# A change to a kernel

A Trainium2 kernel in Tile. Each change is traced through the code before it is run; then its result is given, and at the end why.

## The kernel

This version passes the check below.

~~~python
from contextlib import ExitStack
import concourse.bass as bass
import concourse.tile as tile
from concourse import mybir
from concourse.masks import make_identity
from concourse._compat import with_exitstack
F32 = mybir.dt.float32
AF = mybir.ActivationFunctionType
ALU = mybir.AluOpType
AX = mybir.AxisListType
PSUM = bass.MemoryType.PSUM
P = 128
H = 8
HF = 16
EPS = 1e-5
TINY = 1e-24
class InOrder:
    def __init__(self, tc, engine):
        self._tc, self._engine = tc, engine
    def __getattr__(self, name):
        method = getattr(self._engine, name)
        return lambda *args, **kw: self._tc.keep_in_program_order(method(*args, **kw))
@with_exitstack
def gated_block_kernel(
    ctx: ExitStack,
    tc: tile.TileContext,
    x: bass.AP,
    cx: bass.AP,
    g_xattn: bass.AP,
    g_ffn: bass.AP,
    ln_g: bass.AP,
    ln_b: bass.AP,
    w_in: bass.AP,
    wp_w1: bass.AP,
    wp_b1: bass.AP,
    wp_ln_g: bass.AP,
    wp_ln_b: bass.AP,
    wp_w2: bass.AP,
    wp_b2: bass.AP,
    w_out: bass.AP,
    b_out: bass.AP,
    Wq: bass.AP,
    Wk: bass.AP,
    Wv: bass.AP,
    Wo: bass.AP,
    Wff: bass.AP,
    out: bass.AP,
):
    nc = tc.nc
    B, S, D = x.shape
    M = cx.shape[1]
    NT = S // P
    NTOK = B * S
    NCTX = B * M
    GB = 4
    HD = H * P
    const = ctx.enter_context(tc.tile_pool(name="const", bufs=1))
    pa = ctx.enter_context(tc.tile_pool(name="pa", bufs=2))
    sw = ctx.enter_context(tc.tile_pool(name="sw", bufs=1))
    dram = ctx.enter_context(tc.tile_pool(name="dram", bufs=2, space=bass.MemoryType.DRAM))
    ps = ctx.enter_context(tc.tile_pool(name="ps", bufs=3, space=PSUM))
    ps_s = ctx.enter_context(tc.tile_pool(name="ps_s", bufs=2, space=PSUM))
    ps_z = ctx.enter_context(tc.tile_pool(name="ps_z", bufs=1, space=PSUM))
    pe, act, dve, pool = (
        InOrder(tc, e) for e in (nc.tensor, nc.scalar, nc.vector, nc.gpsimd)
    )
    x_v = x.rearrange("b (p t) d -> p b t d", t=NT)
    o_v = out.rearrange("b (p t) d -> p b t d", t=NT)
    c_v = cx.rearrange("b m d -> (b m) d")
    ident = const.tile([P, P], F32, name="ident")
    make_identity(nc, ident)
    ones = const.tile([P, P], F32, name="ones")
    dve.memset(ones, 1.0)
    nhalf = const.tile([P, 16], F32, name="nhalf")
    dve.memset(nhalf, -0.5)
    nquart = const.tile([P, H], F32, name="nquart")
    dve.memset(nquart, -0.25)
    phalf = const.tile([H, 1], F32, name="phalf")
    dve.memset(phalf, 0.5)
    gcol = const.tile([P, 2], F32, name="gcol")
    bcol = const.tile([P, 2], F32, name="bcol")
    with nc.allow_non_contiguous_dma(reason="256 values, once"):
        act.dma_start(out=gcol, in_=ln_g.rearrange("(c p) -> p c", p=P))
        act.dma_start(out=bcol, in_=ln_b.rearrange("(c p) -> p c", p=P))
    gates = const.tile([P, 2], F32, name="gates")
    act.dma_start(out=gates[:, 0:1], in_=g_xattn.partition_broadcast(P))
    act.dma_start(out=gates[:, 1:2], in_=g_ffn.partition_broadcast(P))
    winT = const.tile([P, 2, HD], F32, name="winT")
    woutT = const.tile([P, H, D], F32, name="woutT")
    ffw = {}
    for name in ("q", "k", "v"):
        ffw[name] = const.tile([P, 2, D], F32, name=f"w_{name}")
    w_of = const.tile([P, 2, 2 * D], F32, name="w_of")
    kT_all = const.tile([P, 2, NCTX], F32, name="kT_all")
    mv_x = const.tile([P, B * NT, 2], F32, name="mv_x")
    rstd_x = const.tile([P, B * NT], F32, name="rstd_x")
    nmr_x = const.tile([P, B * NT], F32, name="nmr_x")
    aw = const.tile([P, 2, H], F32, name="aw")
    tg = const.tile([P, 2], F32, name="tg")
    def rsqrt_of(r, v):
        rows, n = v.shape
        pool.tensor_tensor(r, v, nhalf[0:rows, 0:n], ALU.pow)
    def rsqrt(src, v, n, tag, rows=P, least=None):
        r = src.tile([rows, n], F32, tag=tag, name=tag)
        if least is None:
            pool.tensor_scalar(r, v, EPS, None, ALU.add)
        else:
            pool.tensor_scalar(r, v, least, None, ALU.max)
        rsqrt_of(r, r)
        return r
    def mm_tile():
        return ps.tile([P, 512], F32, tag="mm", name="mm")
    def head_stats(src, rows, n, tag):
        st = pa.tile([rows, n, 6], F32, tag=f"{tag}st", name=f"{tag}st")
        for i in range(n):
            dve.bn_stats(st[:, i, :], src(i))
        t = pa.tile([rows, 4, n], F32, tag=f"{tag}t", name=f"{tag}t")
        s, d, m2, n2 = (t[:, i, :] for i in range(4))
        dve.tensor_tensor(s, st[:, :, 1], st[:, :, 4], ALU.add)
        dve.tensor_tensor(d, st[:, :, 1], st[:, :, 4], ALU.subtract)
        dve.tensor_tensor(m2, st[:, :, 2], st[:, :, 5], ALU.add)
        dve.scalar_tensor_tensor(d, d, P / 4.0, d, ALU.mult, ALU.mult)
        dve.scalar_tensor_tensor(s, s, P / 4.0, s, ALU.mult, ALU.mult)
        dve.tensor_tensor(m2, m2, d, ALU.add)
        dve.tensor_tensor(n2, m2, s, ALU.add)
        dve.tensor_scalar(d, m2, P - 1.0, None, ALU.add)
        dve.reciprocal(d, d)
        return m2, n2, d
    def transpose_in(src):
        pt = mm_tile()
        for t in range(NT):
            for c in range(2):
                pe.transpose(
                    pt[:, c * S + t * P : c * S + (t + 1) * P],
                    src[:, t, c * P : (c + 1) * P],
                    ident,
                )
        return pt
    fvx = []
    nrx = const.tile([P, 4, 2 * H], F32, name="nrx")
    kept = [{} for _ in range(B)]
    given = set()
    def run(b, stage, *which):
        key = (b, stage.__name__, which)
        if key not in given:
            given.add(key)
            stage(b, *which)
    def load_x(b):
        xt = pa.tile([P, NT, D], F32, tag="x", name="x", bufs=8)
        nc.sync.dma_start(out=xt, in_=x_v[:, b])
        return xt
    def load_queries(b):
        kept[b]["x"] = load_x(b)
    def norm_inputs(b):
        xn = sw.tile([P, NT, D], F32, tag="wf_n", name="xn")
        for t in range(NT):
            i = b * NT + t
            pool.tensor_scalar(
                xn[:, t, :], kept[b]["x"][:, t, :], mv_x[:, i, 0:1], rstd_x[:, i : i + 1],
                ALU.subtract, ALU.mult,
            )
        kept[b]["xn"] = xn
    def transpose_inputs(b):
        k = kept[b]
        pt = transpose_in(k["xn"])
        xT = pa.tile([P, 2, S], F32, tag="xTc", name="xTc", bufs=1)
        for c in range(2):
            dve.tensor_scalar(
                xT[:, c, :], pt[:, c * S : (c + 1) * S], gcol[:, c : c + 1],
                bcol[:, c : c + 1], ALU.mult, ALU.add,
            )
        k["xTc"] = xT
    def halves_due(b):
        def least(b):
            return 2 * ((min(b, B - 1) * M + M - 1) // P + 1)
        return max(least(b), (least(b) + least(b + 1) + 1) // 2) if b >= 0 else 0
    def key_features(b):
        for half in range(halves_due(b - 1), halves_due(b)):
            i, hh = half // 2, half % 2
            rows = min(P, NCTX - i * P)
            if not fvx:
                for tag in ("wA", "wB"):
                    t = sw.tile([P, 2, HD], F32, tag=tag, name="fvx")
                    fvx.extend(t[:, j, :] for j in range(2))
            fv = fvx[i % 4][0:rows]
            pf = mm_tile()
            for c in range(2):
                pe.matmul(
                    pf[0:rows, :], lhsT=kT_all[:, c, i * P : i * P + rows],
                    rhs=winT[:, c, hh * 512 : (hh + 1) * 512],
                    start=(c == 0), stop=(c == 1),
                )
            act.copy(fv[:, hh * 512 : (hh + 1) * 512], pf[0:rows, :])
    def measure_keys(b):
        for i in range(halves_due(b - 1) // 2, halves_due(b) // 2):
            rows = min(P, NCTX - i * P)
            fv = fvx[i % 4][0:rows]
            nr = nrx[0:rows, i % 4, :]
            m2, n2, rt = head_stats(lambda h: fv[:, h * P : (h + 1) * P], rows, H, "k")
            pool.tensor_tensor(nr[:, 0:H], n2, nquart[0:rows], ALU.pow)
            dve.scalar_tensor_tensor(nr[:, H : 2 * H], m2, P - 1.0, rt, ALU.min, ALU.mult)
    def align_keys(b):
        k = kept[b]
        k["fv"] = sw.tile([P, 4, D], F32, tag="ct", name="fv", bufs=2).rearrange(
            "p a d -> p (a d)"
        )[0:M]
        k["nr"] = pa.tile([M, 2 * H], F32, tag="nr", name="nr")
        at = 0
        while at < M:
            i, row = divmod(b * M + at, P)
            n = min(P - row, M - at)
            nc.sync.dma_start(out=k["fv"][at : at + n], in_=fvx[i % 4][row : row + n])
            nc.sync.dma_start(out=k["nr"][at : at + n], in_=nrx[row : row + n, i % 4, :])
            at += n
    MA = 64
    MR = M - MA
    SL = MA + 32
    def weigh_keys(b):
        k = kept[b]
        k["dk"] = pa.tile([M, H // 2, 2, SL], F32, tag="dk", name="dk", bufs=1)
        pool.tensor_tensor(k["nr"], k["nr"], aw[0:M].rearrange("p w h -> p (w h)"), ALU.mult)
    def scale_keys(b):
        k = kept[b]
        dve.tensor_tensor(
            k["dk"],
            eyes.unsqueeze(1).to_broadcast([M, H // 2, 2, SL]),
            k["nr"][:, 0:H].rearrange("m (g i) -> m g i", i=2).unsqueeze(3).to_broadcast(
                [M, H // 2, 2, SL]
            ),
            ALU.mult,
        )
        for i in range(2):
            dve.tensor_copy(
                k["dk"][:, :, i, M + 16 * i], k["nr"][:, H + i : 2 * H : 2]
            )
    def transpose_keys(b, hh):
        k = kept[b]
        if hh == 0:
            k["fvT"] = pa.tile([P, H, SL], F32, tag="fvT", name="fvT", bufs=2)
        pt = mm_tile()
        for i in range(4):
            h = hh * 4 + i
            pe.matmul(
                pt[:, i * SL : (i + 1) * SL], lhsT=k["fv"][:, h * P : (h + 1) * P],
                rhs=k["dk"][:, h // 2, h % 2, :], start=True, stop=True,
            )
        out = k["fvT"][:, hh * 4 : hh * 4 + 4, :].rearrange("p h m -> p (h m)")
        (act.copy if hh == 0 else dve.tensor_copy)(out, pt[:, 0 : 4 * SL])
    def paired(pt, k, pair, rhs):
        for c in range(2):
            for i in range(2):
                h = 4 * pair + 2 * c + i
                pe.matmul(
                    pt[MA * i : MA * (i + 1), c * S : (c + 1) * S],
                    lhsT=k["fvT"][:, h, 0:MA], rhs=rhs(h), start=True, stop=True,
                )
    def key_outputs(b, pair):
        k = kept[b]
        if "vw" not in k:
            k["vw"] = pa.tile([P, 5, D], F32, tag="vw", name="vw", bufs=2)
        pg = mm_tile()
        if pair < 2:
            paired(pg, k, pair, lambda h: woutT[:, h, :])
            out = k["vw"][:, 2 * pair : 2 * pair + 2, :].rearrange("p g c -> p (g c)")
            (act.copy if pair == 0 else dve.tensor_copy)(out, pg)
            return
        for i in (1, 0):
            for j in range(4):
                n = 32 if i else MR + 1
                pe.matmul(
                    pg[32 * j : 32 * j + n, 0:D], lhsT=k["fvT"][:, 2 * j + i, MA : MA + n],
                    rhs=woutT[:, 2 * j + i, :], start=(i == 1), stop=(i == 0),
                )
        dve.tensor_tensor(k["vw"][:, 4, :], pg[:, 0:D], bias_t, ALU.add)
    def query_ratios(b):
        k = kept[b]
        k["s"] = pa.tile([P, 5, S], F32, tag="s", name="s", bufs=1)
        k["pr"] = mm_tile()
        for t in range(NT):
            pe.matmul(
                k["pr"][:, t * P : (t + 1) * P], lhsT=qrps[b % 2][t].rearrange("p h w -> p (h w)"),
                rhs=ident, start=(t == 0), stop=False,
            )
    def query_scores(b, pair):
        k = kept[b]
        if pair < 2:
            pg = mm_tile()
            paired(pg, k, pair, lambda h: k["fqT"][:, :, h, :])
            out = k["s"][:, 2 * pair : 2 * pair + 2, :].rearrange("p g q -> p (g q)")
            (act.copy if pair == 0 else dve.tensor_copy)(out, pg)
            return
        pg = k.pop("pr")
        for i in range(2):
            for j in range(4):
                n = MR + 16 * i
                pe.matmul(
                    pg[32 * j : 32 * j + n, 0:S], lhsT=k["fvT"][:, 2 * j + i, MA : MA + n],
                    rhs=k["fqT"][:, :, 2 * j + i, :], start=False, stop=(i == 1),
                )
        act.copy(k["s"][:, 4, :], pg[:, 0:S])
    def query_features(b, t, hh):
        k = kept[b]
        if hh == 0:
            k["fq", t] = pa.tile([P, HD], F32, tag="fq", name="fq", bufs=2)
        fq = k["fq", t]
        pf = mm_tile()
        for c in range(2):
            pe.matmul(
                pf, lhsT=k["xTc"][:, c, t * P : (t + 1) * P],
                rhs=winT[:, c, hh * 512 : (hh + 1) * 512],
                start=(c == 0), stop=(c == 1),
            )
        if hh == 0:
            act.copy(fq[:, 0:512], pf)
        else:
            dve.tensor_copy(fq[:, 512:1024], pf)
    def scale_queries(b, t):
        k = kept[b]
        fq = k["fq", t]
        m2, n2, rt = head_stats(lambda h: fq[:, h * P : (h + 1) * P], P, H, "q")
        rq = pa.tile([P, H], F32, tag="rq", name="rq")
        rsqrt_of(rq, n2)
        fq_h = fq.rearrange("p (h d) -> p h d", d=P)
        pool.tensor_tensor(
            fq_h, fq_h, rq.unsqueeze(2).to_broadcast([P, H, P]), ALU.mult
        )
        dve.scalar_tensor_tensor(
            qrps[b % 2][t][:, :, MR], m2, P - 1.0, rt, ALU.min, ALU.mult
        )
    def turn_queries(b, t):
        k = kept[b]
        if t == 0:
            k["fqT"] = pa.tile([P, S // 32, H, 32], F32, tag="fqT", name="fqT", bufs=1)
        if b < 2:
            for hh in range(2):
                pt = mm_tile()
                for i in range(4):
                    h = hh * 4 + i
                    pe.transpose(
                        pt[:, i * P : (i + 1) * P], k["fq", t][:, h * P : (h + 1) * P], ident
                    )
                (act.copy if hh == 0 else dve.tensor_copy)(
                    k["fqT"][:, 4 * t : 4 * t + 4, hh * 4 : hh * 4 + 4, :],
                    pt.rearrange("p (h i a) -> p i h a", h=4, a=32),
                )
            return
        fb = pa.tile([P, 4, H, 32], F32, tag="fb", name="fb", bufs=2)
        dve.transpose(
            fb.rearrange("p j h a -> p h j a"),
            k["fq", t].rearrange("p (h j a) -> p h j a", j=4, a=32),
        )
        fd = dram.tile([P, 4, H * 32], F32, tag="fd", name="fd")
        nc.sync.dma_start(out=fd, in_=fb.rearrange("p j h a -> p j (h a)"))
        for j in range(4):
            nc.sync.dma_start(
                out=k["fqT"][32 * j : 32 * j + 32, 4 * t : 4 * t + 4].rearrange(
                    "p i h a -> p i (h a)"
                ),
                in_=fd[:, j].rearrange("(i p) n -> p i n", p=32),
            )
    def attend(b, t):
        k = kept[b]
        po = mm_tile()
        for c in range(5):
            pe.matmul(
                po[:, 0:D], lhsT=k["s"][:, c, t * P : (t + 1) * P], rhs=k["vw"][:, c, :],
                start=(c == 0), stop=(c == 4),
            )
        dve.scalar_tensor_tensor(
            k["x"][:, t, :], po[:, 0:D], tg[:, 0:1], k["x"][:, t, :], ALU.mult, ALU.add
        )
    def ff_stats(b, t):
        k = kept[b]
        st = pa.tile([P, 6], F32, tag="st2", name="st2", bufs=4)
        mv = pa.tile([P, 2], F32, tag="mv2", name="mv2", bufs=4)
        dve.bn_stats(st, k["x"][:, t, :])
        dve.bn_aggr(mv, st)
        k["mv", t] = mv
        k["rs", t] = rsqrt(pa, mv[:, 1:2], 1, "rs2")
    def ff_norm(b, t):
        k = kept[b]
        if t == 0:
            k["xf"] = pa.tile([P, NT, D], F32, tag="xf", name="xf", bufs=1)
        dve.tensor_scalar(
            k["xf"][:, t, :], k["x"][:, t, :], k["mv", t][:, 0:1], k["rs", t][:, 0:1],
            ALU.subtract, ALU.mult,
        )
    def ff_transpose(b):
        k = kept[b]
        pt = transpose_in(k["xf"])
        xT = pa.tile([P, 2, S], F32, tag="xT", name="xT", bufs=1)
        act.copy(xT.rearrange("p c s -> p (c s)"), pt)
        k["xT"] = xT
    def ff_project(b, which):
        k = kept[b]
        xT = k["xT"]
        pp = mm_tile()
        for co in range(2):
            for c in range(2):
                pe.matmul(
                    pp[:, co * S : (co + 1) * S],
                    lhsT=ffw[which][:, c, co * P : (co + 1) * P],
                    rhs=xT[:, c, :],
                    start=(c == 0),
                    stop=(c == 1),
                )
        if which == "k":
            kT = pa.tile([P, 2, S], F32, tag="kTf", name="kTf", bufs=1)
            act.copy(kT.rearrange("p c s -> p (c s)"), pp)
            k["kTf"] = kT
        else:
            q2 = pa.tile([P, 2, 2, S], F32, tag="q2", name="q2", bufs=1)
            for i in range(2):
                act.mul(q2[:, i].rearrange("p c s -> p (c s)"), pp, par16[:, i : i + 1])
            k["q2"] = q2
    def ff_values(b):
        k = kept[b]
        pp = mm_tile()
        for t in range(NT):
            for c in range(2):
                pe.matmul(
                    pp[:, t * D : (t + 1) * D], lhsT=k["xT"][:, c, t * P : (t + 1) * P],
                    rhs=ffw["v"][:, c, :], start=(c == 0), stop=(c == 1),
                )
        v = pa.tile([P, NT, D], F32, tag="v", name="v", bufs=1)
        act.copy(v.rearrange("p t d -> p (t d)"), pp)
        k["v"] = v
    def scores(b, u):
        k = kept[b]
        g, kt = u // 2, u % 2
        sc = [ps_s.tile([P, 2, 2, S], F32, tag="sc", name="sc") for _ in range(2)]
        for j in range(4):
            rows = slice(32 * j, 32 * j + 32)
            pe.matmul(
                sc[j // 2][:, j % 2, :, :],
                lhsT=k["kTf"][rows, g, kt * P : (kt + 1) * P],
                rhs=k["q2"][rows, :, g, :],
                start=True,
                stop=True,
            )
        for jp in range(2):
            nm = pa.tile([P, 2, 2], F32, tag="nm", name="nm", bufs=4)
            dve.tensor_reduce(nm, sc[jp], AX.X, ALU.max, negate=True)
            k["sc", u, jp] = sc[jp], nm
        k["sums", u] = pa.tile([P, 4, 2], F32, tag="sums", name="sums")
    def exponents(b, u, jp):
        k = kept[b]
        sc, nm = k.pop(("sc", u, jp))
        e = pa.tile([P, 2, 2, S], F32, tag="e", name="e", bufs=5)
        for j in range(2):
            for i in range(2):
                act.activation(
                    e[:, j, i, :], sc[:, j, i, :], AF.Exp, bias=nm[:, j, i : i + 1],
                    accum_out=k["sums", u][:, 2 * jp + j, i : i + 1],
                )
        k["e", u, jp] = e
    def scale_values(b, u):
        k = kept[b]
        g, kt = u // 2, u % 2
        sums = k.pop(("sums", u))
        dve.reciprocal(sums, sums)
        dve.tensor_tensor(
            vzs[u % 2][:, :, 0:4:3, :],
            k["v"][:, kt, g * P : (g + 1) * P].rearrange("p (j i d) -> p j i d", i=2, d=16),
            sums.unsqueeze(3).to_broadcast([P, 4, 2, 16]),
            ALU.mult,
        )
    def mix_values(b, u):
        k = kept[b]
        g, kt = u // 2, u % 2
        if u == 0:
            k["zp"] = ps_z.tile([P, 2, S], F32, tag="zp", name="zp")
        es = [k.pop(("e", u, jp)) for jp in range(2)]
        for i in range(2):
            for j in range(4):
                pe.matmul(
                    k["zp"][32 * j : 32 * j + 32, g, :],
                    lhsT=vzs[u % 2][:, j, 2 * i : 2 * i + 2, :].rearrange("p i d -> p (i d)"),
                    rhs=es[j // 2][:, j % 2, i, :],
                    start=(i == 0 and kt == 0),
                    stop=(i == 1 and kt == NT - 1),
                )
        if u == 3:
            zT = pa.tile([P, 2, S], F32, tag="zT", name="zT", bufs=1)
            dve.tensor_copy(zT, k.pop("zp"))
            k["zT"] = zT
    def ff_out(b, t):
        k = kept[b]
        pu = mm_tile()
        for c in range(2):
            pe.matmul(
                pu, lhsT=k["zT"][:, c, t * P : (t + 1) * P], rhs=w_of[:, c, :],
                start=(c == 0), stop=(c == 1),
            )
        if t == 0:
            k["nn"] = pa.tile([P, 2, NT], F32, tag="nn", name="nn")
            k["u"] = pa.tile([P, NT, D], F32, tag="u", name="u")
        ge = pa.tile([P, D], F32, tag="ge", name="ge")
        act.activation(
            ge, pu[:, 0:D], AF.Square, accum_out=k["nn"][:, 0, t : t + 1]
        )
        dve.tensor_copy(k["u"][:, t, :], pu[:, D : 2 * D])
    def ff_norm_first(b):
        k = kept[b]
        k["i1"] = rsqrt(pa, k["nn"][:, 0, :], NT, "i1", least=TINY)
        for t in range(NT):
            ge = pa.tile([P, D], F32, tag="ge", name="ge")
            act.activation(
                ge, k["u"][:, t, :], AF.Square, scale=k["i1"][:, t : t + 1],
                accum_out=k["nn"][:, 1, t : t + 1],
            )
    def ff_norm_second(b):
        k = kept[b]
        i2 = rsqrt(pa, k["nn"][:, 1, :], NT, "i2", least=TINY)
        pool.tensor_tensor(i2, i2, k["i1"], ALU.mult)
        k["i2"] = i2
    def ff_gelu(b):
        k = kept[b]
        u, i2 = k["u"], k["i2"]
        for t in range(NT):
            act.activation(u[:, t, :], u[:, t, :], AF.Gelu, scale=i2[:, t : t + 1])
    def warm_exponentials(b):
        dry = pa.tile([1, 1], F32, tag="dry", name="dry")
        act.activation(dry, ones[0:1, 0:1], AF.Exp)
    def ff_add(b):
        u = kept[b]["u"]
        dve.scalar_tensor_tensor(kept[b]["x"], u, tg[:, 1:2], kept[b]["x"], ALU.mult, ALU.add)
        nc.sync.dma_start(out=o_v[:, b], in_=kept[b]["x"])
        kept[b] = None
    xs = {}
    NG = B // 2
    def load_group(g):
        for b in (2 * g, 2 * g + 1):
            xs[b] = load_x(b)
    w_in_n = sw.tile([P, H, D], F32, tag="wA", name="w_in_n")
    w_out_n = sw.tile([P, 2, HD], F32, tag="wB", name="w_out_n")
    def load_w_in(i):
        nc.sync.dma_start(
            out=w_in_n[:, 4 * i : 4 * i + 4, :],
            in_=w_in.rearrange("(h d) k -> d h k", d=P)[:, 4 * i : 4 * i + 4, :],
        )
    def load_w_out():
        nc.sync.dma_start(out=w_out_n, in_=w_out.rearrange("(c p) e -> p c e", p=P))
    wf_n = sw.tile([P, 2, D], F32, tag="wf_n", name="wf_n")
    def load_ff(*pairs):
        for w_t, w in pairs:
            nc.sync.dma_start(out=w_t, in_=w.rearrange("(c p) o -> p c o", p=P))
    cts = {}
    def load_ctx(g):
        ct = sw.tile([P, 4, D], F32, tag="ct", name="ct", bufs=2)
        n = min(4, NCTX // P - 4 * g)
        if n > 0:
            nc.sync.dma_start(
                out=ct[:, 0:n, :],
                in_=c_v[4 * g * P : (4 * g + n) * P].rearrange("(t p) d -> p t d", p=P),
            )
        if n < 4:
            nc.sync.dma_start(out=ct[0 : NCTX % P, n, :], in_=c_v[(4 * g + n) * P : NCTX])
        cts[g] = ct
    load_group(0)
    load_group(1)
    load_group(2)
    load_w_in(0)
    load_group(3)
    load_w_in(1)
    load_ctx(0)
    load_w_out()
    load_ctx(1)
    grow = sw.tile([P, D], F32, name="grow")
    nc.sync.dma_start(out=grow, in_=ln_g.partition_broadcast(P))
    w1_n = sw.tile([P, D], F32, name="w1_n")
    nc.sync.dma_start(out=w1_n, in_=wp_w1)
    w2_n = sw.tile([3, P], F32, name="w2_n")
    nc.sync.dma_start(out=w2_n, in_=wp_w2)
    b1_r = sw.tile([1, P], F32, name="b1_r")
    nc.sync.dma_start(out=b1_r, in_=wp_b1.unsqueeze(0))
    b2_r = sw.tile([1, 3], F32, name="b2_r")
    nc.sync.dma_start(out=b2_r, in_=wp_b2.unsqueeze(0))
    bo_n = sw.tile([1, D], F32, name="bo_n")
    nc.sync.dma_start(out=bo_n, in_=b_out.unsqueeze(0))
    wpg = sw.tile([H, P], F32, name="wpg")
    nc.sync.dma_start(out=wpg, in_=wp_ln_g.partition_broadcast(H))
    wpb = sw.tile([H, P], F32, name="wpb")
    nc.sync.dma_start(out=wpb, in_=wp_ln_b.partition_broadcast(H))
    xns = []
    for i in range(5):
        xn = sw.tile([P, D + 1], F32, name=f"xna{i}")
        pool.memset(xn[:, D : D + 1], 1.0)
        xns.append(xn)
    gram = ps_s.tile([P, 2, 2, S], F32, tag="sc", name="sc").rearrange("p c i s -> p c (i s)")
    def x_stats(g):
        for k in range(4 * g, 4 * g + 4):
            st = sw.tile([P, 6], F32, tag="st", name="st", bufs=4)
            dve.bn_stats(st, xs[k // NT][:, k % NT, :])
            dve.bn_aggr(mv_x[:, k, :], st)
    def x_scales(g):
        cols = slice(4 * g, 4 * g + 4)
        r = rstd_x[:, cols]
        pool.tensor_scalar(r, mv_x[:, cols, 1], 1.0 + EPS, EPS * EPS, ALU.mult, ALU.add)
        rsqrt_of(r, r)
        nm = nmr_x[:, cols]
        pool.tensor_scalar(nm, mv_x[:, cols, 0], -1.0, None, ALU.mult)
        pool.tensor_tensor(nm, nm, r, ALU.mult)
    def x_norm(k):
        act.activation(
            xns[k % 5][:, 0:D], xs[k // NT][:, k % NT, :], AF.Identity,
            bias=nmr_x[:, k : k + 1], scale=rstd_x[:, k : k + 1],
        )
    def x_gram(k):
        xn = xns[k % 5]
        for c in range(2):
            pe.matmul(
                gram[:, c, 0 : D + 1 - c * P],
                lhsT=xn[:, c * P : (c + 1) * P],
                rhs=xn[:, c * P : D + 1],
                start=(k == 0),
                stop=(k == B * NT - 1),
            )
    mvs = {}
    ksum = sw.tile([P, 2, 5], F32, name="ksum")
    def ctx_parts(g):
        return [(t, min(P, NCTX - (4 * g + t) * P)) for t in range(4) if (4 * g + t) * P < NCTX]
    def ctx_stats(g):
        ct = cts[g]
        mv = sw.tile([P, 4, 2], F32, tag="mvc", name="mvc", bufs=2)
        r = sw.tile([P, 4], F32, tag="rc", name="rc", bufs=2)
        parts = ctx_parts(g)
        if parts[-1][1] < P:
            dve.memset(mv, 1.0)
        for t, rows in parts:
            st = sw.tile([P, 6], F32, tag="st", name="st", bufs=4)
            dve.bn_stats(st[0:rows], ct[0:rows, t, :])
            dve.bn_aggr(mv[0:rows, t, :], st[0:rows])
        pool.tensor_scalar(r, mv[:, :, 1], EPS, None, ALU.add)
        rsqrt_of(r, r)
        mvs[g] = mv, r
    def ctx_norm(g):
        ct = cts[g]
        mv, r = mvs[g]
        for t, rows in ctx_parts(g):
            (dve if t < 2 else pool).tensor_scalar(
                ct[0:rows, t, :], ct[0:rows, t, :], mv[0:rows, t, 0:1], r[0:rows, t : t + 1],
                ALU.subtract, ALU.mult,
            )
    def ctx_transpose(g, c):
        pt = mm_tile()
        n = 0
        for t, rows in ctx_parts(g):
            pe.transpose(
                pt[:, t * P : t * P + rows], cts[g][0:rows, t, c * P : (c + 1) * P],
                ident[0:rows, 0:rows],
            )
            n += rows
        act.activation(
            kT_all[:, c, 4 * g * P : 4 * g * P + n], pt[:, 0:n], AF.Identity,
            bias=bcol[:, c : c + 1], scale=gcol[:, c : c + 1],
            accum_out=ksum[:, c, g : g + 1],
        )
    def transpose_w_in(c, hh):
        pt = mm_tile()
        for i in range(4):
            pe.transpose(
                pt[:, i * P : (i + 1) * P], w_in_n[:, hh * 4 + i, c * P : (c + 1) * P], ident
            )
        act.copy(winT[:, c, hh * 512 : (hh + 1) * 512], pt)
    def transpose_w_out(hp):
        pt = mm_tile()
        for i in range(4):
            h, c = hp * 2 + i // 2, i % 2
            pe.transpose(
                pt[:, i * P : (i + 1) * P], w_out_n[:, c, h * P : (h + 1) * P], ident
            )
        act.copy(woutT[:, hp * 2 : hp * 2 + 2, :].rearrange("p h c -> p (h c)"), pt)
    w1T = sw.tile([P, 2, P], F32, name="w1T")
    w2T = sw.tile([P, 3], F32, name="w2T")
    def transpose_predictor():
        pt = mm_tile()
        for c in range(2):
            pe.transpose(pt[:, c * P : (c + 1) * P], w1_n[:, c * P : (c + 1) * P], ident)
        pe.transpose(pt[:, 2 * P : 2 * P + 3], w2_n, ident[0:3, 0:3])
        act.copy(w1T.rearrange("p c o -> p (c o)"), pt[:, 0 : 2 * P])
        act.copy(w2T, pt[:, 2 * P : 2 * P + 3])
    woT = sw.tile([P, 2, D], F32, tag="gs", name="woT")
    def transpose_wo():
        pt = mm_tile()
        for c in range(2):
            for co in range(2):
                pe.transpose(
                    pt[:, c * D + co * P : c * D + (co + 1) * P],
                    w_of[:, co, c * P : (c + 1) * P],
                    ident,
                )
        act.copy(woT.rearrange("p c o -> p (c o)"), pt)
    def multiply_wo_wff():
        pt = mm_tile()
        for co in range(2):
            for c in range(2):
                pe.matmul(
                    pt[:, co * D : (co + 1) * D],
                    lhsT=woT[:, c, co * P : (co + 1) * P],
                    rhs=wf_n[:, c, :],
                    start=(c == 0),
                    stop=(c == 1),
                )
        dve.tensor_copy(w_of[:, :, D : 2 * D], pt.rearrange("p (c o) -> p c o", c=2))
    wcs = []
    def centre_w_in(c):
        if c == 0:
            wcs.append(sw.tile([P, 2, HD], F32, tag="wB", name="wc"))
        wm = sw.tile([P, H], F32, tag="wm", name="wm", bufs=2)
        winT_h = winT[:, c, :].rearrange("p (h d) -> p h d", d=P)
        dve.tensor_reduce(wm, winT_h, AX.X, ALU.add)
        dve.tensor_scalar(wm, wm, 1.0 / P, None, ALU.mult)
        pool.tensor_tensor(
            wcs[0][:, c, :].rearrange("p (h d) -> p h d", d=P),
            winT_h,
            wm.unsqueeze(2).to_broadcast([P, H, P]),
            ALU.subtract,
        )
    bias_t = const.tile([P, D], F32, name="bias_t")
    def gate():
        act.activation(tg, gates, AF.Tanh)
    def lay_out_bias():
        pt = mm_tile()
        pe.matmul(pt[0:32, 0:D], lhsT=sel, rhs=bo_n, start=True, stop=True)
        dve.tensor_copy(bias_t[0:32, :], pt[0:32, 0:D])
    par = const.tile([P, 2], F32, name="par")
    par16 = const.tile([P, 2], F32, name="par16")
    qrps, vzs = [], []
    for i in range(2):
        qrps.append([const.tile([P, H, 16], F32, name=f"qrp{i}{t}") for t in range(NT)])
        vzs.append(const.tile([P, 4, 4, 16], F32, name=f"vz{i}"))
    eyes = const.tile([M, 2, SL], F32, name="eyes")
    offd = sw.tile([P, P], F32, name="offd")
    sel = sw.tile([1, 32], F32, name="sel")
    def set_constants():
        dve.memset(sel, 0.0)
        dve.memset(sel[:, MR + 1 : MR + 2], 1.0)
        pool.memset(par[:, 0:1], 0.0)
        pool.memset(par[:, 1:2], 1.0)
        for j in range(4):
            pool.memset(par[32 * j : 32 * j + 16, 0:1], 1.0)
            pool.memset(par[32 * j : 32 * j + 16, 1:2], 0.0)
        pool.tensor_scalar(par16, par, 1.0 / 16.0, None, ALU.mult)
        for qrp in qrps[0] + qrps[1]:
            pool.memset(qrp, 0.0)
            pool.memset(qrp[:, 0, MR + 1 : MR + 2], 1.0)
        pool.memset(bias_t, 0.0)
        pool.memset(eyes, 0.0)
        for i in range(2):
            pool.tensor_copy(eyes[:, i, 0:MA], ident[0:M, 0:MA])
            pool.tensor_copy(
                eyes[:, i, MA + 16 * i : MA + 16 * i + MR], ident[0:M, MA:M]
            )
        for vz in vzs:
            pool.memset(vz, 0.0)
        dve.tensor_scalar(offd, ident, -1.0, 1.0, ALU.mult, ALU.add)
    set_constants()
    between = {
        1: [(transpose_w_in, 0, 0), (transpose_w_in, 1, 0), (load_ff, (w_of[:, :, 0:D], Wo))],
        2: [(ctx_stats, 0), (transpose_w_in, 0, 1), (transpose_w_in, 1, 1)],
        3: [(ctx_norm, 0), (transpose_w_out, 0), (transpose_w_out, 1)],
        4: [(ctx_stats, 1), (transpose_w_out, 2), (transpose_w_out, 3)],
        5: [(ctx_norm, 1), (ctx_transpose, 0, 0), (ctx_transpose, 0, 1), (load_ctx, 2)],
        6: [(centre_w_in, 0), (load_ff, (wf_n, Wff))],
        7: [(ctx_transpose, 1, 0), (ctx_transpose, 1, 1), (load_ctx, 3), (ctx_stats, 2)],
        8: [(ctx_norm, 2), (transpose_wo,)],
        9: [(ctx_stats, 3), (transpose_predictor,)],
        10: [(ctx_norm, 3), (ctx_transpose, 2, 0), (ctx_transpose, 2, 1), (load_ctx, 4)],
        11: [(centre_w_in, 1), (multiply_wo_wff,)],
        12: [
            (ctx_transpose, 3, 0), (ctx_transpose, 3, 1), (ctx_stats, 4),
            (load_ff, *((ffw[n], w) for n, w in zip("qkv", (Wq, Wk, Wv)))),
        ],
        13: [(ctx_norm, 4), (gate,)],
        14: [(ctx_transpose, 4, 0), (ctx_transpose, 4, 1), (lay_out_bias,)],
    }
    for g in range(-2, NG):
        if g + 2 < NG:
            x_stats(g + 2)
            x_scales(g + 2)
        if g == -1:
            for k in range(3):
                x_norm(k)
        if g < 0:
            continue
        extra = between.get(g, [])
        for i in range(4):
            k = 4 * g + i
            if k + 3 < B * NT:
                x_norm(k + 3)
            x_gram(k)
            if i < len(extra):
                stage, *which = extra[i]
                stage(*which)
        if g + 4 < NG:
            load_group(g + 4)
        elif g + 4 < NG + 2:
            for b in (2 * (g + 4 - NG), 2 * (g + 4 - NG) + 1):
                run(b, load_queries)
        if g == NG - 2:
            run(0, norm_inputs)
    wc = wcs[0]
    sums_x = sw.tile([P, 2], F32, name="sums_x")
    for c in range(2):
        dve.tensor_copy(sums_x[:, c : c + 1], gram[:, c, D - c * P : D - c * P + 1])
    lb = sw.tile([P, 2, 2], F32, name="lb")
    gx = sw.tile([P, 2], F32, name="gx")
    dve.tensor_tensor(gx, sums_x, gcol, ALU.mult)
    dve.scalar_tensor_tensor(lb[:, :, 0], bcol, NTOK / 2.0, gx, ALU.mult, ALU.add)
    dve.tensor_copy(lb[:, :, 1], bcol)
    bl = sw.tile([P, 2, 2], F32, name="bl")
    dve.tensor_copy(bl[:, :, 0], bcol)
    dve.tensor_copy(bl[:, :, 1], lb[:, :, 0])
    pt = mm_tile()
    for c in range(2):
        pe.transpose(pt[0:2, c * P : (c + 1) * P], lb[:, c, :], ident)
        pe.transpose(pt[0:2, D + c * P : D + (c + 1) * P], bl[:, c, :], ident)
    lbT = sw.tile([P, 2 * D], F32, tag="fc", name="lbT", bufs=2)[0:2]
    dve.tensor_copy(lbT, pt[0:2, :])
    gs = sw.tile([P, 2, D], F32, tag="gs", name="gs")
    for c in range(2):
        dve.scalar_tensor_tensor(
            gs[:, c, c * P : D], gram[:, c, 0 : D - c * P], gcol[:, c : c + 1],
            grow[:, c * P : D], ALU.mult, ALU.mult,
        )
    run(0, transpose_inputs)
    run(1, norm_inputs)
    pt = mm_tile()
    for c in range(2):
        pe.matmul(
            pt[:, c * D + c * P : (c + 1) * D], lhsT=lbT[:, c * P : (c + 1) * P],
            rhs=lbT[:, D + c * P : 2 * D], start=True, stop=True,
        )
    for c in range(2):
        dve.tensor_tensor(
            gs[:, c, c * P : D], gs[:, c, c * P : D], pt[:, c * D + c * P : (c + 1) * D], ALU.add
        )
    qk = sw.tile([P, 2, 2], F32, name="qk")
    dve.scalar_tensor_tensor(qk[:, :, 0], gx, 1.0 / NTOK, bcol, ALU.mult, ALU.add)
    dve.tensor_reduce(qk[:, :, 1], ksum, AX.X, ALU.add)
    dve.tensor_scalar(qk[:, :, 1], qk[:, :, 1], 1.0 / NCTX, None, ALU.mult)
    run(0, query_features, 0, 0)
    pt = mm_tile()
    pe.transpose(pt[:, 0:P], gs[:, 0, P:D], ident)
    act.copy(gs[:, 1, 0:P], pt[:, 0:P])
    pt = mm_tile()
    for h in range(H):
        for c in range(2):
            pe.matmul(
                pt[:, 2 * h : 2 * h + 2],
                lhsT=winT[:, c, h * P : (h + 1) * P],
                rhs=qk[:, c, :],
                start=(c == 0),
                stop=(c == 1),
            )
    feat = sw.tile([P, 2, H], F32, name="feat")
    dve.tensor_copy(feat, pt[:, 0 : 2 * H].rearrange("p (h w) -> p w h", w=2))
    y = sw.tile([P, 2, HD], F32, tag="wA", name="y")
    def correlate(co, hh):
        cs = slice(hh * 512, (hh + 1) * 512)
        pt = mm_tile()
        for c in range(2):
            pe.matmul(
                pt, lhsT=gs[:, c, co * P : (co + 1) * P], rhs=wc[:, c, cs],
                start=(c == 0), stop=(c == 1),
            )
        if co == 0:
            dve.tensor_copy(y[:, co, cs], pt)
        else:
            act.copy(y[:, co, cs], pt)
    correlate(0, 0)
    pt = mm_tile()
    for c in range(2):
        pe.matmul(
            pt[0:H, 0:P], lhsT=feat[:, c, :], rhs=w1T[:, c, :], start=(c == 0), stop=False
        )
    pe.matmul(pt[0:H, 0:P], lhsT=ones[0:1, 0:H], rhs=b1_r, start=False, stop=True)
    h1 = sw.tile([H, P], F32, name="h1")
    dve.tensor_copy(h1, pt[0:H, 0:P])
    sth = sw.tile([H, 6], F32, name="sth")
    mvh = sw.tile([H, 2], F32, name="mvh")
    dve.bn_stats(sth, h1)
    dve.bn_aggr(mvh, sth)
    rh = rsqrt(sw, mvh[:, 1:2], 1, "rh", rows=H)
    correlate(1, 0)
    correlate(0, 1)
    dve.tensor_scalar(h1, h1, mvh[:, 0:1], rh[:, 0:1], ALU.subtract, ALU.mult)
    dve.tensor_tensor(h1, h1, wpg, ALU.mult)
    dve.tensor_tensor(h1, h1, wpb, ALU.add)
    dve.tensor_scalar(h1, h1, 0.0, None, ALU.max)
    run(0, query_features, 0, 1)
    correlate(1, 1)
    pt = mm_tile()
    pe.transpose(pt[:, 0:H], h1, ident[0:H, 0:H])
    h1T = sw.tile([P, H], F32, name="h1T")
    dve.tensor_copy(h1T, pt[:, 0:H])
    fcs = sw.tile([P, H], F32, name="fcs")
    def square_up(hh):
        pt = mm_tile()
        for i in range(4):
            hs = slice((hh * 4 + i) * P, (hh * 4 + i + 1) * P)
            for c in range(2):
                pe.matmul(
                    pt[:, i * P : (i + 1) * P], lhsT=wc[:, c, hs], rhs=y[:, c, hs],
                    start=(c == 0), stop=(c == 1),
                )
        fc = sw.tile([P, 4, P], F32, tag="fc", name="fc", bufs=2)
        dve.scalar_tensor_tensor(
            fc,
            pt.rearrange("p (h d) -> p h d", d=P),
            1.0 / NTOK,
            offd.unsqueeze(1).to_broadcast([P, 4, P]),
            ALU.mult,
            ALU.mult,
        )
        for i in range(4):
            act.activation(
                fc[:, i, :], fc[:, i, :], AF.Square,
                accum_out=fcs[:, hh * 4 + i : hh * 4 + i + 1],
            )
    run(0, scale_queries, 0)
    square_up(0)
    run(0, query_features, 1, 0)
    pt = mm_tile()
    pe.matmul(pt[0:H, 0:3], lhsT=h1T, rhs=w2T, start=True, stop=False)
    pe.matmul(pt[0:H, 0:3], lhsT=ones[0:1, 0:H], rhs=b2_r, start=False, stop=True)
    lg = sw.tile([H, 3], F32, name="lg")
    dve.tensor_copy(lg, pt[0:H, 0:3])
    lm = sw.tile([H, 1], F32, name="lm")
    dve.tensor_reduce(lm, lg, AX.X, ALU.max, negate=True)
    square_up(1)
    lsum = sw.tile([H, 1], F32, name="lsum")
    act.activation(lg, lg, AF.Exp, bias=lm, accum_out=lsum)
    dve.reciprocal(lsum, lsum)
    dve.tensor_scalar(lg, lg, lsum[:, 0:1], None, ALU.mult)
    run(0, query_features, 1, 1)
    pt = mm_tile()
    pe.matmul(pt[0:H, 0:1], lhsT=fcs, rhs=ones[:, 0:1], start=True, stop=True)
    ds = sw.tile([H, 1], F32, name="ds")
    dve.tensor_copy(ds, pt[0:H, 0:1])
    pool.tensor_tensor(ds, ds, phalf, ALU.pow)
    act.activation(ds, ds, AF.Exp, scale=-5.0 / (P * P))
    run(1, transpose_inputs)
    run(0, key_features)
    run(0, measure_keys)
    run(0, align_keys)
    hw = sw.tile([H, 1], F32, name="hw")
    dve.scalar_tensor_tensor(hw, lg[:, 1:2], ds[:, 0:1], lg[:, 0:1], ALU.mult, ALU.add)
    pool.tensor_tensor(hw, hw, phalf, ALU.pow)
    dg = sw.tile([H, 2, H], F32, name="dg")
    dve.tensor_scalar(dg[:, 0, :], ident[0:H, 0:H], hw[:, 0:1], None, ALU.mult)
    dve.tensor_scalar(dg[:, 1, :], ident[0:H, 0:H], lg[:, 2:3], 4.0, ALU.mult, ALU.mult)
    run(0, turn_queries, 0)
    pt = mm_tile()
    pe.matmul(
        pt[:, 0 : 2 * H], lhsT=ones[0:H, :], rhs=dg.rearrange("p w h -> p (w h)"),
        start=True, stop=True,
    )
    dve.tensor_copy(aw.rearrange("p w h -> p (w h)"), pt[:, 0 : 2 * H])
    run(0, weigh_keys)
    run(0, scale_keys)
    run(0, scale_queries, 1)
    run(1, query_features, 0, 0)
    run(0, transpose_keys, 0)
    run(0, transpose_keys, 1)
    run(1, query_features, 0, 1)
    for pair in (2, 0, 1):
        run(0, key_outputs, pair)
    run(1, key_features)
    run(0, turn_queries, 1)
    run(0, query_ratios)
    for pair in range(3):
        run(0, query_scores, pair)
    run(1, measure_keys)
    run(1, align_keys)
    run(0, attend, 0)
    run(0, ff_stats, 0)
    run(0, ff_norm, 0)
    run(1, query_features, 1, 0)
    run(0, attend, 1)
    run(0, ff_stats, 1)
    run(0, ff_norm, 1)
    run(1, query_features, 1, 1)
    run(1, weigh_keys)
    run(1, scale_keys)
    run(1, scale_queries, 0)
    run(1, scale_queries, 1)
    run(0, ff_transpose)
    run(0, ff_project, "k")
    run(0, ff_project, "q")
    run(0, ff_values)
    cycle = [
        (4, load_queries),
        (-1, mix_values, 3),
        (0, scores, 0),
        (2, transpose_inputs),
        (0, exponents, 0, 0),
        (-1, ff_out, 0),
        (-1, ff_out, 1),
        (0, exponents, 0, 1),
        (2, query_features, 0, 0),
        (0, scale_values, 0),
        (2, query_features, 0, 1),
        (1, query_ratios),
        (-1, ff_norm_first),
        (-1, ff_norm_second),
        (0, scores, 1),
        (1, query_scores, 0),
        (0, exponents, 1, 0),
        (1, query_scores, 1),
        (1, query_scores, 2),
        (0, exponents, 1, 1),
        (0, mix_values, 0),
        (2, weigh_keys),
        (2, scale_queries, 0),
        (2, query_features, 1, 0),
        (0, scale_values, 1),
        (2, query_features, 1, 1),
        (0, scores, 2),
        (0, exponents, 2, 0),
        (0, mix_values, 1),
        (2, turn_queries, 0),
        (1, attend, 0),
        (1, ff_stats, 0),
        (2, scale_keys),
        (1, attend, 1),
        (0, exponents, 2, 1),
        (-1, ff_gelu),
        (2, warm_exponentials),
        (1, ff_norm, 0),
        (1, ff_stats, 1),
        (0, scale_values, 2),
        (3, key_features),
        (1, ff_norm, 1),
        (2, scale_queries, 1),
        (2, transpose_keys, 0),
        (2, transpose_keys, 1),
        (1, ff_transpose),
        (0, scores, 3),
        (0, mix_values, 2),
        (2, key_outputs, 2),
        (2, key_outputs, 0),
        (2, key_outputs, 1),
        (3, norm_inputs),
        (2, turn_queries, 1),
        (3, measure_keys),
        (3, align_keys),
        (0, exponents, 3, 0),
        (1, ff_project, "k"),
        (0, exponents, 3, 1),
        (1, ff_project, "q"),
        (1, ff_values),
        (0, scale_values, 3),
        (-1, ff_add),
    ]
    for n in range(-4, B + 1):
        for ahead, stage, *which in cycle:
            if 0 <= n + ahead < B:
                run(n + ahead, stage, *which)
_INS = [
    "x", "ctx_1024", "g_xattn", "g_ffn",
    "L0_xattn_ln_g", "L0_xattn_ln_b", "L0_xattn_w_in",
    "L0_xattn_wp_w1", "L0_xattn_wp_b1", "L0_xattn_wp_ln_g", "L0_xattn_wp_ln_b",
    "L0_xattn_wp_w2", "L0_xattn_wp_b2", "L0_xattn_w_out", "L0_xattn_b_out",
    "L0_ffn_Wq", "L0_ffn_Wk", "L0_ffn_Wv", "L0_ffn_Wo", "L0_ffn_Wff",
]
_OUTS = [((32, 256, 256), "float32")]
def kernel(**inputs):
    import numpy as _np
    import concourse.bacc as _bacc
    import concourse.tile as _tile
    from concourse import mybir as _mybir
    from concourse.bass_utils import run_bass_kernel_spmd as _run
    nc = _bacc.Bacc("TRN2", target_bir_lowering=False, num_devices=1)
    arrays, args = {}, []
    for name in _INS:
        a = _np.ascontiguousarray(inputs[name])
        arrays[f"in_{name}_dram"] = a
        args.append(nc.dram_tensor(f"in_{name}_dram", a.shape, _mybir.dt.from_np(a.dtype), kind="ExternalInput").ap())
    for i, (shape, dtype) in enumerate(_OUTS):
        dt = _mybir.dt.from_np(_np.dtype(dtype))
        args.append(nc.dram_tensor(f"out_{i}_dram", shape, dt, kind="ExternalOutput").ap())
    with _tile.TileContext(nc) as tc:
        gated_block_kernel(tc, *args)
    r = _run(nc, [arrays], core_ids=[0])
    got = tuple(r.results[0][f"out_{i}_dram"] for i in range(len(_OUTS)))
    return got[0]
~~~

## The check

Each version is built for the chip and then run in the instruction-level simulator with its race detector on. The run must end, and the outputs must be finite and agree with the reference within bounds. A version can fail by a data race, a semaphore race, a deadlock, NaN or inf, wrong values, a read of memory that it has not written, or a refusal by the build. The simulator fills memory that was never written with NaN and refuses most reads of bytes that still belong to an earlier tile. Tile gives a tile its slot at its first write; tiles of one tag take their slots in the order in which the code first writes them, while other ready work may be reordered; a deadlock over slots is found when the kernel is built.

## Change 1, to the kernel above

~~~diff
--- before.py
+++ after.py
@@ -559,42 +559,40 @@
         cts[g] = ct
     load_group(0)
     load_group(1)
+    load_w_in(0)
     load_group(2)
-    load_w_in(0)
+    load_w_in(1)
     load_group(3)
-    load_w_in(1)
     load_ctx(0)
-    load_w_out()
-    load_ctx(1)
     grow = sw.tile([P, D], F32, name="grow")
-    nc.sync.dma_start(out=grow, in_=ln_g.partition_broadcast(P))
+    act.dma_start(out=grow, in_=ln_g.partition_broadcast(P))
     w1_n = sw.tile([P, D], F32, name="w1_n")
-    nc.sync.dma_start(out=w1_n, in_=wp_w1)
+    act.dma_start(out=w1_n, in_=wp_w1)
     w2_n = sw.tile([3, P], F32, name="w2_n")
-    nc.sync.dma_start(out=w2_n, in_=wp_w2)
+    act.dma_start(out=w2_n, in_=wp_w2)
     b1_r = sw.tile([1, P], F32, name="b1_r")
-    nc.sync.dma_start(out=b1_r, in_=wp_b1.unsqueeze(0))
+    act.dma_start(out=b1_r, in_=wp_b1.unsqueeze(0))
     b2_r = sw.tile([1, 3], F32, name="b2_r")
-    nc.sync.dma_start(out=b2_r, in_=wp_b2.unsqueeze(0))
+    act.dma_start(out=b2_r, in_=wp_b2.unsqueeze(0))
     bo_n = sw.tile([1, D], F32, name="bo_n")
-    nc.sync.dma_start(out=bo_n, in_=b_out.unsqueeze(0))
+    act.dma_start(out=bo_n, in_=b_out.unsqueeze(0))
     wpg = sw.tile([H, P], F32, name="wpg")
-    nc.sync.dma_start(out=wpg, in_=wp_ln_g.partition_broadcast(H))
+    act.dma_start(out=wpg, in_=wp_ln_g.partition_broadcast(H))
     wpb = sw.tile([H, P], F32, name="wpb")
-    nc.sync.dma_start(out=wpb, in_=wp_ln_b.partition_broadcast(H))
+    act.dma_start(out=wpb, in_=wp_ln_b.partition_broadcast(H))
     xns = []
     for i in range(5):
         xn = sw.tile([P, D + 1], F32, name=f"xna{i}")
         pool.memset(xn[:, D : D + 1], 1.0)
         xns.append(xn)
     gram = ps_s.tile([P, 2, 2, S], F32, tag="sc", name="sc").rearrange("p c i s -> p c (i s)")
-    def x_stats(g):
-        for k in range(4 * g, 4 * g + 4):
+    def x_stats(first, last):
+        for k in range(first, last):
             st = sw.tile([P, 6], F32, tag="st", name="st", bufs=4)
             dve.bn_stats(st, xs[k // NT][:, k % NT, :])
             dve.bn_aggr(mv_x[:, k, :], st)
-    def x_scales(g):
-        cols = slice(4 * g, 4 * g + 4)
+    def x_scales(first, last):
+        cols = slice(first, last)
         r = rstd_x[:, cols]
         pool.tensor_scalar(r, mv_x[:, cols, 1], 1.0 + EPS, EPS * EPS, ALU.mult, ALU.add)
         rsqrt_of(r, r)
@@ -633,14 +631,17 @@
             dve.bn_aggr(mv[0:rows, t, :], st[0:rows])
         pool.tensor_scalar(r, mv[:, :, 1], EPS, None, ALU.add)
         rsqrt_of(r, r)
-        mvs[g] = mv, r
+        nm = sw.tile([P, 4], F32, tag="nmc", name="nmc", bufs=2)
+        pool.tensor_scalar(nm, mv[:, :, 0], -1.0, None, ALU.mult)
+        pool.tensor_tensor(nm, nm, r, ALU.mult)
+        mvs[g] = nm, r
     def ctx_norm(g):
         ct = cts[g]
-        mv, r = mvs[g]
+        nm, r = mvs[g]
         for t, rows in ctx_parts(g):
-            (dve if t < 2 else pool).tensor_scalar(
-                ct[0:rows, t, :], ct[0:rows, t, :], mv[0:rows, t, 0:1], r[0:rows, t : t + 1],
-                ALU.subtract, ALU.mult,
+            act.activation(
+                ct[0:rows, t, :], ct[0:rows, t, :], AF.Identity,
+                bias=nm[0:rows, t : t + 1], scale=r[0:rows, t : t + 1],
             )
     def ctx_transpose(g, c):
         pt = mm_tile()
@@ -757,47 +758,48 @@
         dve.tensor_scalar(offd, ident, -1.0, 1.0, ALU.mult, ALU.add)
     set_constants()
     between = {
-        1: [(transpose_w_in, 0, 0), (transpose_w_in, 1, 0), (load_ff, (w_of[:, :, 0:D], Wo))],
-        2: [(ctx_stats, 0), (transpose_w_in, 0, 1), (transpose_w_in, 1, 1)],
-        3: [(ctx_norm, 0), (transpose_w_out, 0), (transpose_w_out, 1)],
-        4: [(ctx_stats, 1), (transpose_w_out, 2), (transpose_w_out, 3)],
-        5: [(ctx_norm, 1), (ctx_transpose, 0, 0), (ctx_transpose, 0, 1), (load_ctx, 2)],
-        6: [(centre_w_in, 0), (load_ff, (wf_n, Wff))],
-        7: [(ctx_transpose, 1, 0), (ctx_transpose, 1, 1), (load_ctx, 3), (ctx_stats, 2)],
-        8: [(ctx_norm, 2), (transpose_wo,)],
-        9: [(ctx_stats, 3), (transpose_predictor,)],
-        10: [(ctx_norm, 3), (ctx_transpose, 2, 0), (ctx_transpose, 2, 1), (load_ctx, 4)],
-        11: [(centre_w_in, 1), (multiply_wo_wff,)],
-        12: [
-            (ctx_transpose, 3, 0), (ctx_transpose, 3, 1), (ctx_stats, 4),
+        1: [(transpose_w_in, 0, 0), (transpose_w_in, 1, 0), (ctx_stats, 0)],
+        2: [(transpose_w_in, 0, 1), (transpose_w_in, 1, 1), (load_w_out,)],
+        3: [(centre_w_in, 0), (ctx_norm, 0), (load_ctx, 1)],
+        4: [(ctx_transpose, 0, 0), (ctx_transpose, 0, 1), (load_ff, (w_of[:, :, 0:D], Wo))],
+        5: [(transpose_w_out, 0), (transpose_w_out, 1), (ctx_stats, 1), (load_ctx, 2)],
+        6: [(transpose_w_out, 2), (transpose_w_out, 3), (ctx_norm, 1), (load_ff, (wf_n, Wff))],
+        7: [(ctx_transpose, 1, 0), (ctx_transpose, 1, 1), (ctx_stats, 2), (load_ctx, 3)],
+        8: [(centre_w_in, 1), (ctx_norm, 2), (transpose_wo,)],
+        9: [(ctx_transpose, 2, 0), (ctx_transpose, 2, 1), (ctx_stats, 3), (load_ctx, 4)],
+        10: [
+            (ctx_norm, 3), (transpose_predictor,),
             (load_ff, *((ffw[n], w) for n, w in zip("qkv", (Wq, Wk, Wv)))),
         ],
-        13: [(ctx_norm, 4), (gate,)],
-        14: [(ctx_transpose, 4, 0), (ctx_transpose, 4, 1), (lay_out_bias,)],
+        11: [(ctx_transpose, 3, 0), (ctx_transpose, 3, 1), (ctx_stats, 4)],
+        12: [(ctx_norm, 4), (multiply_wo_wff,)],
+        13: [(ctx_transpose, 4, 0), (ctx_transpose, 4, 1), (gate,)],
+        14: [(lay_out_bias,)],
     }
-    for g in range(-2, NG):
+    for first in (0, 2, 4):
+        last = min(first + 2, 4) if first < 4 else 8
+        x_stats(first, last)
+        x_scales(first, last)
+    for k in range(3):
+        x_norm(k)
+    for g in range(NG):
         if g + 2 < NG:
-            x_stats(g + 2)
-            x_scales(g + 2)
-        if g == -1:
-            for k in range(3):
-                x_norm(k)
-        if g < 0:
-            continue
+            x_stats(4 * g + 8, 4 * g + 12)
+            x_scales(4 * g + 8, 4 * g + 12)
         extra = between.get(g, [])
         for i in range(4):
             k = 4 * g + i
             if k + 3 < B * NT:
                 x_norm(k + 3)
             x_gram(k)
+            if i == 1 and g + 4 < NG:
+                load_group(g + 4)
+            elif i == 1 and g + 4 < NG + 2:
+                for b in (2 * (g + 4 - NG), 2 * (g + 4 - NG) + 1):
+                    run(b, load_queries)
             if i < len(extra):
                 stage, *which = extra[i]
                 stage(*which)
-        if g + 4 < NG:
-            load_group(g + 4)
-        elif g + 4 < NG + 2:
-            for b in (2 * (g + 4 - NG), 2 * (g + 4 - NG) + 1):
-                run(b, load_queries)
         if g == NG - 2:
             run(0, norm_inputs)
     wc = wcs[0]
~~~

### Trace

1. The hunks, in order.
 - Initial loads: `load_w_in(0)` and `load_w_in(1)` move ahead by one group each. `load_w_out()` and `load_ctx(1)` leave the start-up. Eight small loads (`grow` to `wpb`) go from `nc.sync` to `act.dma_start`.
 - `x_stats` and `x_scales` take `first, last` in place of a group. They touch `mv_x`, `rstd_x`, `nmr_x` and tag `st`.
 - `ctx_stats` adds `nm` (tag `nmc`, bufs 2, [P, 4]). `ctx_norm` becomes an in-place `act.activation` with bias `nm` and scale `r`.
 - `between` is rewritten. It moves users of tags `wA`, `wB`, `ct` and `wf_n`.
 - The main loop: statistics start with (0,2), (2,4), (4,8). `load_group(g + 4)` moves to i == 1, before the extra stage.

2. Small loads on the Activation queue. Does an operand become illegal? They are plain DMAs from DRAM into SBUF, and the passing `act.dma_start(out=gcol, ...)` has the same form. Each destination is a bufs=1 tile under its own name with no earlier owner, so none has a slot to wait for. All eight are issued before `x_norm(0)`, and the in-order Activation engine waits for no slot at them.

3. Statistics ranges. `for first in (0, 2, 4)`: first=0 gives last=min(2,4)=2; first=2 gives 4; first=4 gives 8. Columns 0..7 are covered. The loop at g covers 4g+8..4g+11: g=0 gives 8..11, g=6 gives 32..35, g=13 (15 < 16) gives 60..63. With B=32 and NT=2 there are 64 columns, all covered once. `x_norm(k + 3)` at g=0, i=3 is x_norm(6), inside 0..7. At g=1, i=1 it is x_norm(8), scaled at the start of g=0. Every column has a writer before its reader.

4. `load_group(g + 4)` at i == 1. Tag `x` has bufs=8, four groups of two tiles, so group g+4 takes the slots of group g. The readers of group g are `x_stats` (already issued) and `x_norm(4g..4g+3)`. The last one is issued at i=0 as `x_norm(k + 3)` with k=4g. At i == 1 no reader of the old tiles remains later in the code. For g=12 and 13 `load_queries` takes the slots of groups 12 and 13 in the same way.

5. `ctx_norm` by activation. Old form: (ct - mean) * r. New form: r*ct + nm with nm = -mean*r. `pool.tensor_scalar(nm, mv[:, :, 0], -1.0, ...)` then `pool.tensor_tensor(nm, nm, r, ALU.mult)` write nm from initialised mv: a partial group gets `dve.memset(mv, 1.0)`, but a group with fewer than four parts that are all full would leave columns unset, as it would have for r before. M is not printed, so that case is left open. Bias and scale are [rows, 1] fp32 operands in SBUF, which the Trainium skill allows for ACTIVATE as per-partition pointers. Values agree.

6. Tag `ct`, bufs=2. Group 0 is loaded at the start, group 1 at g=3. Group 2 takes group 0's slot at g=5, i=3; group 0's last readers are `ctx_transpose, 0, 0/1` at g=4. Group 3 at g=7, i=3 follows `ctx_transpose, 1` at g=7, i=0 and 1. Group 4 at g=9, i=3 follows `ctx_transpose, 2` at i=0 and 1. All readers come before the reuse.

7. Tag `wA` and `wf_n`. `w_in_n` is read at g=1 and 2; `y` writes `wA` after the loop. `wf_n` is loaded at g=6 and read by `multiply_wo_wff` at g=12; `norm_inputs` takes the tag at g=14. `w_of` is loaded at g=4, read by `transpose_wo` at g=8. `woT` is written at 8 and read at 12, before `gs`. These are in order.

8. Tag `wB`, default bufs=1 in pool `sw`. Its tiles are `w_out_n` and then `wc`. First write of `w_out_n`: `load_w_out` at g=2, i=2. First write of `wc`: the `pool.tensor_tensor(wcs[0][:, c, :]...)` of `centre_w_in, 0`, now at g=3, i=0. The readers of `w_out_n` are `transpose_w_out` 0 and 1 at g=5 and 2 and 3 at g=6. So `wc` asks for the slot while four reading stages of its holder are still to come. In the old table the transposes stood at g=3 and 4 and `centre_w_in, 0` at g=6, after them.

9. Can that wait simply be long? The wait sits on the `pool` wrapper, whose instructions are held by `keep_in_program_order`. The question is whether the transposes can run without any later Pool instruction.
 - `x_scales` at g=3 covers columns 20..23 and is before `centre_w_in, 0` on Pool. `x_scales` at g=4 covers 24..27 and is after it.
 - g=4 on PE: x_gram(16..19) and `ctx_transpose, 0`, which needs `ctx_norm, 0` on Activation (g=3, i=1) and `ctx_stats, 0` on Pool (g=1): available.
 - g=5, i=0: x_norm(23), x_gram(20), transpose_w_out(0): these can run.
 - g=5, i=1: x_norm(24) reads `rstd_x[:, 24:25]`, written by the g=4 `x_scales` on Pool. Activation stops here. On PE x_gram(21) and transpose_w_out(1) may still run.
 - g=6, i=0: x_gram(24) reads `xns[4]` as written by x_norm(24), and PE in program order places `transpose_w_out, 2` behind x_gram(24). It cannot run, nor can `transpose_w_out, 3`.

10. The circle closes: `wc`'s first write on Pool waits for the release of `w_out_n`; the release waits for transpose_w_out(2) and (3) on PE; PE waits at x_gram(24) for x_norm(24); x_norm(24) waits for `x_scales(24, 28)`; that is behind the `wc` write on Pool. Could reordering save it? Tensor, Activation and Pool instructions of all these stages go through `InOrder`, so none may pass another on its engine. Could `wc` get the slot before `w_out_n`? The load is written first in the code, and tiles of one tag are first written in that order.

11. Remaining place: `centre_w_in, 0` reads `winT[:, 0, :]`, both halves written by g=2. `centre_w_in, 1` at g=8 is after the transposes and raises nothing new.

12. Weighing: steps 2 to 4, 6 and 7 close, and step 5 leaves only an unseen shape. Step 10 is a cycle certain on every schedule allowed by the program-order rule, and it is met while slots are being assigned. Nothing is computed wrongly before that. The forecast is a deadlock over the single `wB` slot, found when the kernel is built.

Verdict before the run: it deadlocks (chance of passing: 3 in 100).

### Result

The version deadlocked.

~~~text
DeadlockException: Deadlock detected!
Tile wc_402 (needed by I-406, InstTensorTensor from kernel.py::22) is waiting for a slot of tag 'wB' of pool 'sw' (bufs=1); all of that tag's slots are held by w_out_n_109.
Tile ct_648 (needed by I-649, InstDMACopy from kernel.py::553) is waiting for a slot of tag 'ct' (without tag= or offset=, a tile's tag is its name) of pool 'sw' (bufs=2); all of that tag's slots are held by ct_421, ct_534.
Tile x_564 (needed by I-565, InstDMACopy from kernel.py::150) is waiting for a slot of tag 'x' (without tag= or offset=, a tile's tag is its name) of pool 'pa' (bufs=8); all of that tag's slots are held by x_366, x_368, x_410, x_412, x_454, x_456, x_499, x_501.
If the tiles on a line above must be live at the same time, raise bufs= for their tag or give some of them another tag.
  line 1086, in kernel: with _tile.TileContext(nc) as tc:
~~~

## Trying a fix

Steps 8 to 10 found this fault: `wc_402` is the first write of `centre_w_in, 0` at g=3, and `w_out_n_109` holds the single `wB` slot for `transpose_w_out` at g=5 and 6. The `ct_648` and `x_564` lines are loads stalled behind that circle.

~~~diff
--- before.py
+++ after.py
@@ -761,10 +761,10 @@
         1: [(transpose_w_in, 0, 0), (transpose_w_in, 1, 0), (ctx_stats, 0)],
         2: [(transpose_w_in, 0, 1), (transpose_w_in, 1, 1), (load_w_out,)],
-        3: [(centre_w_in, 0), (ctx_norm, 0), (load_ctx, 1)],
+        3: [(ctx_norm, 0), (load_ctx, 1)],
         4: [(ctx_transpose, 0, 0), (ctx_transpose, 0, 1), (load_ff, (w_of[:, :, 0:D], Wo))],
         5: [(transpose_w_out, 0), (transpose_w_out, 1), (ctx_stats, 1), (load_ctx, 2)],
         6: [(transpose_w_out, 2), (transpose_w_out, 3), (ctx_norm, 1), (load_ff, (wf_n, Wff))],
         7: [(ctx_transpose, 1, 0), (ctx_transpose, 1, 1), (ctx_stats, 2), (load_ctx, 3)],
-        8: [(centre_w_in, 1), (ctx_norm, 2), (transpose_wo,)],
+        8: [(centre_w_in, 0), (centre_w_in, 1), (ctx_norm, 2), (transpose_wo,)],
         9: [(ctx_transpose, 2, 0), (ctx_transpose, 2, 1), (ctx_stats, 3), (load_ctx, 4)],
         10: [
~~~

All four `transpose_w_out` stages now precede the first `wc` write at g=8, so `wB` is free by then. Row 8 holds four stages, which the four-step loop can issue, and `wm` has two slots. Recounting `ct`, `x`, `rc`, `nmc`, `wf_n` and `gs` finds every reader ahead of its slot's reuse. The moved loads and the activation form of `ctx_norm` have not yet run to the end, so a hidden second fault is the remaining risk. Chance of passing: 88 in 100.

The patched version passed the check.

The run confirms that moving the first centring behind all the transposes removes the deadlock and that the rest of the change passes; the patched version was not run on a chip. The patch cures the fault for the check. It gives up the centring's early place at g=3, and both centrings now fall at g=8. Row 12 has room for both as well; that placement was not run.

## Why change 1 failed

The rule, from the code and the message: a one-slot tag passes on only after the holder's last reader, and that reader must not depend on work queued behind the new tile's first write. What protected these lines before the change was the old table: the output-weight transposes stood at g=3 and 4, and the first centring at g=6.

On a chip. The build stops while the instructions are being ordered, so no program exists and nothing reaches a chip.

The trace in hindsight. The forecast of a deadlock was right, by the right cause. Steps 8 to 10 decided it, and their columns, positions and engine order recount correctly. A false statement stands in step 8: "Its tiles are `w_out_n` and then `wc`". A third tile, `fvx`, also takes `wB`, in `key_features`; it comes later and does not alter the cycle. Step 5 left open unset `mv` columns because M is not printed; the patched version keeps that `nm` code and passed, which settles the doubt for the simulator and these shapes.

To carry over. When stages that share a one-slot tag are rescheduled, check that every reader of the old tile comes before the new tile's first write, or else that no such reader depends, through engine order, data or other slots, on work queued behind that write.
